# Gated cross-attention, then a top-4 mixture-of-experts layer with quantised weights

A Trainium2 kernel in raw Bass, and a series of changes to it. Each change is traced through the code, then its result is given.

Each engine runs its own instruction stream inside one block, and named semaphores order every handover between engines. The gpsimd block first fills constants and counts them in `pool_const`; the sync queue loads inputs and packed expert weights into two weight buffers. The gated attention part updates `X`. The scalar and vector engines then split the normalised rows into two half-precision parts, and the routing picks `TOP_K` experts per token and builds token lists in `tok`. Routed work goes through slots of 128 list places: gpsimd gathers rows into `xg[:, b]`, the engines compute the expert, the scalar engine writes the weighted result to `y_sb[:, b]`, and gpsimd adds it into `out` with an accumulating indirect DMA. Buffer `b` is the slot number modulo 2, and `added` counts the adds that have landed.

## The inputs

The reference program's inputs, by name, type and shape:

~~~text
x: float32 [4, 512, 512]
ctx_512: float32 [4, 512, 128]
g_xattn: float32 [1]
g_ffn: float32 [1]
L0_xattn_W: float32 [1, 256]
L0_xattn_b: float32 [1]
L0_ffn_gate_w: float32 [16, 512]
L0_ffn_gate_up_packed: int32 [16, 64, 768]
L0_ffn_gate_up_scales: float32 [16, 4, 768]
L0_ffn_down_packed: int32 [16, 48, 512]
L0_ffn_down_scales: float32 [16, 3, 512]
L0_ffn_shared_gate_up_packed: int32 [64, 768]
L0_ffn_shared_gate_up_scales: float32 [4, 768]
L0_ffn_shared_down_packed: int32 [48, 512]
L0_ffn_shared_down_scales: float32 [3, 512]
~~~

## The kernel

This version passes the check below. Parts that the changes do not touch are left out, as marked.

~~~python
import math
from contextlib import ExitStack
import concourse.bass as bass
from concourse import mybir
F32, F16 = mybir.dt.float32, mybir.dt.float16
I32, U16 = mybir.dt.int32, mybir.dt.uint16
ALU = mybir.AluOpType
ACT = mybir.ActivationFunctionType
AX = mybir.AxisListType.X
P = 128
LN_EPS = 1e-5
P_ASEM = 0.6
TOP_K = 4
NIB = 8
NIB_HALF = NIB // 2
X_SCALE = 2.0 ** 4
W_SCALE = 2.0 ** 8
R_SCALE = 2.0 ** 6
CODE_SCALE = 2.0 ** 14
SPLITTER = 2.0 ** 15 + 1
def gated_xattn_moe(nc, x, ctx_512, g_xattn, g_ffn, xattn_w, xattn_b, gate_w, gu_packed, gu_scales,
                    dn_packed, dn_scales, sh_gu_packed, sh_gu_scales, sh_dn_packed, sh_dn_scales, out):
    B, S, H = x.shape
    D = ctx_512.shape[2]
    E = gu_packed.shape[0]
    GU = gu_packed.shape[2]
    I = GU // 2
    NT = B * S // P
    TB = S // P
    HC = H // P
    IC = I // P
    GR = H // NIB
    G_GU = gu_scales.shape[1]
    RG = P // NIB
    NE = E + 1
    T = B * S
    ROW = H + E
    KMAX = T // P
    SLOTS = T * TOP_K // P + E
    DUMP = T
# ... lines 41 to 46 left out
    gu_s_dram = nc.dram_tensor("gu_scale_halves", (2, NE, G_GU, GU), F16, kind="Internal").ap()
    rows_dram = nc.dram_tensor("token_rows", (T + P, ROW), F32, kind="Internal").ap()
    dn_s_dram = nc.dram_tensor("dn_scale_halves", (2, NE, IC, H), F16, kind="Internal").ap()
    with ExitStack() as ctx:
        def sb(name, shape, dt):
            return ctx.enter_context(nc.sbuf_tensor(name, shape, dt))
        def psum(name, shape, dt):
            return ctx.enter_context(nc.psum_tensor(name, shape, dt))
        def sem(name):
            return ctx.enter_context(nc.semaphore(name))
        X = sb("X", [P, NT, H], F32)
# ... lines 58 to 100 left out
        ROWS_AHEAD = 4
# ... lines 102 to 132 left out
        slot_room = wdn[:, 1].rearrange("p a c n -> p (a c n)")
        slot_ge = slot_room[:, 0:SLOTS * E].rearrange("p (s e) -> p s e", e=E)
        slot_nt = slot_room[:, SLOTS * E:2 * SLOTS * E].rearrange("p (s e) -> p s e", e=E)
        xg = room_b[:, 0:2 * ROW].rearrange("p (b n) -> p b n", b=2)
        at = [2 * ROW]
        def in_room_b(shape, dt):
            n = math.prod(shape[1:])
            piece = room_b[:, at[0]:at[0] + n]
            at[0] += n
            assert at[0] <= B * S
            if dt != F32:
                piece = piece.bitcast(dt)
            return piece.rearrange("p (a b) -> p a b", a=shape[1]) if len(shape) == 3 else piece
        tok = in_room_b([P, E * KMAX + 1], I32)
        tokf = in_room_b([P, E * KMAX], F32)
        tok0 = in_room_b([P, E * KMAX], F32)
        wide = wgu[:, 1].rearrange("p a c n -> p (a c n)")[:, 0:8 * E * NT].bitcast(F32)
        total = wide[:, 0:E * NT].rearrange("p (e i) -> p e i", i=NT)
        rank = wide[:, E * NT:2 * E * NT].rearrange("p (e i) -> p e i", i=NT)
        ranki = wide[:, 2 * E * NT:3 * E * NT].bitcast(I32)
        rankm = wide[:, 3 * E * NT:4 * E * NT].bitcast(I32)
        rank_k = sb("rank_k", [P, E * NT], F16)
        rank_q = sb("rank_q", [P, E, NT], F16)
        tri = sb("tri", [P, P], F16)
        ones16 = sb("ones16", [P, P], F16)
        sel16 = sb("sel16", [P, NT * E], F16)
        token1 = sb("token1", [P, NT], F16)
        dump_row = sb("dump_row", [P, 1], F32)
        tiles_i = sb("tiles_i", [P, E], I32)
        tiles_f = sb("tiles_f", [P, E], F32)
        cum_f = sb("cum_f", [P, E], F32)
        odd_i = sb("odd_i", [P, 1], I32)
        odd_f = sb("odd_f", [P, 1], F32)
        first_f = sb("first_f", [P, E], F32)
        TILES_ROOM = 2 * KMAX
        first_tiles_i = sb("first_tiles_i", [P, E], I32)
        pairs_i = sb("pairs_i", [P, 1], I32)
        slot_f = sb("slot_f", [P, 2, SLOTS], F32)
        slot_i = sb("slot_i", [P, 2, SLOTS], I32)
        iota_s = sb("iota_s", [P, SLOTS], F32)
        idx_g = sb("idx_g", [P, 2], I32)
        idx_s = sb("idx_s", [P, 2], I32)
        wslot = sb("wslot", [P, 2], F32)
        xTs = xn.rearrange("p b h -> p (b h)").bitcast(F16).rearrange("p (b n) -> p b n", b=2)
        y_sb = xmix
        gu_ps = psum("gu_ps", [P, 4, 512], F32)
        bank = [gu_ps[:, i, :] for i in range(4)] + [psum(f"bank{i}", [P, 512], F32)[:, :] for i in range(4, 8)]
        g_ps, u_ps = bank[0:2], bank[2:4]
        y_ps = bank[5:7]
        sj_ps = bank[0:4]
        tp_ps = bank[4:6]
        lg_ps = bank[6]
        si_ps = bank[7]
        rt_ps = bank[7]
# ... lines 187 to 192 left out
        ld_w = [sem("ld_w0"), sem("ld_w1")]
        pool_const = sem("pool_const")
        ctxT_ps_ready = sem("ctxT_ps_ready")
        ctxT_ready = sem("ctxT_ready")
# ... lines 197 to 234 left out
        rows_zero = sem("rows_zero")
        sel_ready = sem("sel_ready")
        count_ready = sem("count_ready")
        onehot_ready = sem("onehot_ready")
        place_ready = sem("place_ready")
        ln_ready = sem("ln_ready")
        xmix_ready = sem("xmix_ready")
        list_ready = sem("list_ready")
        route_ready = sem("route_ready")
        cw_ready = sem("cw_ready")
        xg_ld = [sem("xg_ld0"), sem("xg_ld1")]
        tx_done = sem("tx_done")
        xTs_done = sem("xTs_done")
        wslot_done = sem("wslot_done")
        yev_done = sem("yev_done")
        added = sem("added")
        idx_g_ready = sem("idx_g_ready")
        idx_s_ready = sem("idx_s_ready")
        block = ctx.enter_context(nc.Block())
        def chunk_h(ap, c):
            return ap.rearrange("p (q c) -> p c q", c=HC)[:, c, :]
        def load_expert(sp, gp, dp, buf, n):
            for f in range(2):
                sp.dma_start(gu_raw[f:P:2, buf, :].bitcast(U16)[:, 0:2 * GU - f], gp.bitcast(U16)[:, f:])\
                    .then_inc(ld_w[buf], 16)
            for hl in range(2):
                sp.dma_start(gu_sc[:, buf, hl, :],
                             gu_s_dram[hl, n].unsqueeze(1).broadcast_to([G_GU, P // G_GU, GU])).then_inc(ld_w[buf], 16)
            for t in range(IC):
                sp.dma_start(dn_raw[:, buf, t, :],
                             dp[t * RG:(t + 1) * RG].unsqueeze(1).broadcast_to([RG, NIB, H])).then_inc(ld_w[buf], 16)
            for hl in range(2):
                sp.dma_start(dn_sc[:, buf, hl, :, :],
                             dn_s_dram[hl, n].unsqueeze(0).broadcast_to([P, IC, H])).then_inc(ld_w[buf], 16)
        LOADS = 2 + 2 + IC + 2
        def loaded(n):
            return 16 * LOADS * (n // 2 + 1)
        POOL_CONST = 14
        SPLIT_STEPS = 10
        @block.sync
        def _(sp):
            for k in range(2):
                sp.dma_start(wij[:, k:k + 1], xattn_w.rearrange("o (k p) -> k p o", p=P)[k],
                             allow_slow_non_contiguous=True).then_inc(ld_const, 16)
            sp.dma_start(bias[:, :], xattn_b.unsqueeze(0).broadcast_to([P, 1])).then_inc(ld_const, 16)
            sp.dma_start(gates[:, 0:1], g_xattn.unsqueeze(0).broadcast_to([P, 1])).then_inc(ld_const, 16)
            sp.dma_start(gates[:, 1:2], g_ffn.unsqueeze(0).broadcast_to([P, 1])).then_inc(ld_const, 16)
            sp.dma_start(gws[:, :], gate_w).then_inc(ld_const, 16)
            sp.dma_start(sc_all[0:G_GU, :], sh_gu_scales).then_inc(ld_sc, 16)
            sp.dma_start(sc_all[G_GU:NE * G_GU, :], gu_scales.rearrange("e g n -> (e g) n")).then_inc(ld_sc, 16)
            sp.dma_start(sd_all[0:IC, :], sh_dn_scales).then_inc(ld_sc, 16)
            sp.dma_start(sd_all[IC:NE * IC, :], dn_scales.rearrange("e g n -> (e g) n")).then_inc(ld_sc, 16)
            for b in range(B):
                sp.dma_start(ctxs[:, b * TB:(b + 1) * TB, :], ctx_t[b]).then_inc(ld_ctx[b], 16)
            for b in range(B):
                sp.dma_start(X[:, b * TB:(b + 1) * TB, :], x_t[b]).then_inc(ld_x[b], 16)
            sp.wait_ge(vs, SPLIT_STEPS)
            for hl in range(2):
                sp.dma_start(gu_s_dram[hl].rearrange("e g n -> (e g) n"), sc_h[:, hl, :]).then_inc(st_sc, 16)
                sp.dma_start(dn_s_dram[hl].rearrange("e g n -> (e g) n"), sd_h[:, hl, :]).then_inc(st_sc, 16)
            sp.wait_ge(st_sc, 64)
            load_expert(sp, sh_gu_packed, sh_dn_packed, 0, 0)
            load_expert(sp, gu_packed[0], dn_packed[0], 1, 1)
            for i in range(NT):
                sp.wait_ge(xh_ready, i + 1)
                sp.wait_ge(xl_ready, i + 1)
                sp.dma_start(rows_dram[i * P:(i + 1) * P, 0:H],
                             xhl[:, i % ROWS_AHEAD].rearrange("p a h -> p (a h)").bitcast(F32))\
                    .then_inc(st_rows[i % ROWS_AHEAD], 16)
            sp.wait_ge(pool_const, POOL_CONST)
            sp.dma_start(rows_dram[T:T + P, :].rearrange("p (a n) -> p a n", a=4),
                         zeros[:, :].unsqueeze(1).broadcast_to([P, 4, ROW // 4])).then_inc(rows_zero, 16)
            sp.dma_start(out[T:T + P, :].rearrange("p (a n) -> p a n", a=4),
                         zeros[:, 0:H // 4].unsqueeze(1).broadcast_to([P, 4, H // 4])).then_inc(st_out, 16)
            sp.wait_ge(cw_ready, 1)
            sp.dma_start(rows_dram[0:T, H:ROW].rearrange("(i p) e -> p i e", p=P), cw[:, :, :])\
                .then_inc(st_cw, 16)
            sp.wait_ge(dq_ready, 1)
            load_expert(sp, gu_packed[1], dn_packed[1], 0, 2)
            for b in range(B):
                sp.wait_ge(acc_done, (b + 1) * TB)
                sp.dma_start(out_t[b], X[:, b * TB:(b + 1) * TB, :]).then_inc(st_out, 16)
            sp.wait_ge(dq_ready, 2)
            load_expert(sp, gu_packed[2], dn_packed[2], 1, 3)
            with sp.Fori(1, E // 2 - 1) as h:
                sp.wait_ge(dq_ready, 2 * h + 1)
                load_expert(sp, gu_packed[2 * h + 1], dn_packed[2 * h + 1], 0, 2 * h + 2)
                sp.wait_ge(dq_ready, 2 * h + 2)
                load_expert(sp, gu_packed[2 * h + 2], dn_packed[2 * h + 2], 1, 2 * h + 3)
            sp.wait_ge(dq_ready, E - 1)
            load_expert(sp, gu_packed[E - 1], dn_packed[E - 1], 0, E)
            sp.wait_ge(st_out, 16 * (B + 1))
        @block.gpsimd
        def _(pool):
            nc.gpsimd.memset(ones[:, :], 1.0).then_inc(pool_const, 1)
            nc.gpsimd.memset(id32[:, :], 0.0).then_inc(pool_const, 1)
            nc.gpsimd.memset(id16[:, :], 0.0).then_inc(pool_const, 1)
            nc.gpsimd.memset(mhalf[:, :], -0.5).then_inc(pool_const, 1)
            nc.gpsimd.iota(dn_shift[:, :], [[0, 1]], base=P - 1, channel_multiplier=-1).then_inc(pool_const, 1)
            nc.gpsimd.memset(zeros[:, :], 0.0).then_inc(pool_const, 1)
            nc.gpsimd.memset(tri[:, :], 1.0).then_inc(pool_const, 1)
            nc.gpsimd.memset(ones16[:, :], 1.0).then_inc(pool_const, 1)
            for dst, pattern, base, mult in ((token1[:, :], [[P, NT]], 1, 1), (dump_row[:, :], [[0, 1]], DUMP + 1, 1),
                                             (iota_s[:, :], [[1, SLOTS]], 0, 0)):
                nc.gpsimd.iota(dst, pattern, base=base, channel_multiplier=mult,
                               allow_small_or_imprecise_dtypes=True).then_inc(pool_const, 1)
            pool.wait_ge(pool_const, 11)
            nc.gpsimd.affine_select(out=tri[:, :], in_=tri[:, :], compare_op=ALU.is_gt, fill=0.0, base=0,
                                    pattern=[[1, P]], channel_multiplier=-1).then_inc(pool_const, 1)
            for ident in (id32, id16):
                nc.gpsimd.affine_select(out=ident[:, :], in_=ident[:, :], compare_op=ALU.not_equal, fill=1.0,
                                        base=0, pattern=[[-1, P]], channel_multiplier=1).then_inc(pool_const, 1)
            def inverse_std(k, b):
                pool.wait_ge(ve_ready[k], b + 1)
                cols = slice(b * TB, (b + 1) * TB)
                nc.gpsimd.tensor_tensor(rstd[:, k, cols], veps[:, k, cols], mhalf[:, cols], ALU.pow).then_inc(rstd_ready[k], 1)
            def scaled_x(b):
                pool.wait_ge(ln_ready, b + 1)
                for i in range(b * TB, (b + 1) * TB):
                    if i >= 2:
                        pool.wait_ge(x1_ready, i - 1)
                    nc.gpsimd.tensor_scalar(xmix[:, i % 2, :], X[:, i, :], lnA[:, i:i + 1], lnB[:, i:i + 1],
                                            ALU.mult, ALU.add).then_inc(xmix_ready, 1)
            def normalised(b):
                pool.wait_ge(rstd_ready[1], b + 1)
                at = slice(b * TB, (b + 1) * TB)
                nc.gpsimd.tensor_scalar(xs2[:, at], rstd[:, 1, at], X_SCALE, None, ALU.mult).then_inc(xs2_ready, 1)
                nc.gpsimd.tensor_scalar(xm2[:, at], rstd[:, 1, at], -X_SCALE, None, ALU.mult).then_inc(xs2_ready, 1)
                pool.wait_ge(xs2_ready, 3 * b + 2)
                nc.gpsimd.tensor_tensor(xm2[:, at], xm2[:, at], mv2[:, at, 0], ALU.mult).then_inc(xs2_ready, 1)
                pool.wait_ge(xs2_ready, 3 * b + 3)
                for i in range(b * TB, (b + 1) * TB):
                    if i >= 2:
                        pool.wait_ge(xh_ready, i - 1)
                        pool.wait_ge(xl_ready, i - 1)
                    else:
                        pool.wait_ge(gwT_ready, 2)
                    nc.gpsimd.tensor_scalar(xn[:, i % 2, :], X[:, i, :], xs2[:, i:i + 1], xm2[:, i:i + 1],
                                            ALU.mult, ALU.add).then_inc(xn_ready, 1)
# ... lines 374 to 385 left out
            normalised(B - 1)
            pool.wait_ge(x1_ready, NT)
            nc.gpsimd.iota(place, [[1, P], [0, NT]], base=1, channel_multiplier=0,
                           allow_small_or_imprecise_dtypes=True).then_inc(place_ready, 1)
            pool.wait_ge(rows_zero, 16)
            for k in range(ROWS_AHEAD):
                pool.wait_ge(st_rows[k], 16 * (NT // ROWS_AHEAD))
            pool.wait_ge(st_cw, 16)
            pool.wait_ge(route_ready, 1)
            inner = pool.value_load(pairs_i[0:1, 0:1], min_val=E // 2 - 2, max_val=SLOTS // 2 - 2)
            def hold_wait():
                nc.gpsimd.tensor_tensor(pool_tick[:, :], ones[:, 0:1], ones[:, 0:1], ALU.mult)
            def gather(s, b):
                col = pool.value_load(slot_i[0:1, 1, bass.ds(s, 1)], min_val=0, max_val=E * KMAX)
                if not isinstance(s, int) or s >= 2:
                    pool.wait_ge(tx_done, s - 1)
                    pool.wait_ge(wslot_done, s - 1)
                pool.wait_ge(route_ready, 1)
                nc.gpsimd.tensor_copy(idx_g[:, b:b + 1], tok[:, bass.ds(col, 1)]).then_inc(idx_g_ready, 1)
                pool.wait_ge(idx_g_ready, s + 1)
                hold_wait()
                nc.gpsimd.indirect_dma_start(xg[:, b, :], None, rows_dram[:, :],
                                             bass.IndirectOffsetOnAxis(idx_g[:, b:b + 1], 0)).then_inc(xg_ld[b], 16)
            def add(s, b):
                col = pool.value_load(slot_i[0:1, 1, bass.ds(s, 1)], min_val=0, max_val=E * KMAX)
                pool.wait_ge(yev_done, s + 1)
                if not isinstance(s, int) or s >= 1:
                    pool.wait_ge(added, 16 * s)
                pool.wait_ge(st_out, 16 * (B + 1))
                nc.gpsimd.tensor_copy(idx_s[:, b:b + 1], tok[:, bass.ds(col, 1)]).then_inc(idx_s_ready, 1)
                pool.wait_ge(idx_s_ready, s + 1)
                hold_wait()
                nc.gpsimd.indirect_dma_start(out[:, :], bass.IndirectOffsetOnAxis(idx_s[:, b:b + 1], 0), y_sb[:, b, :],
                                             None, compute_op=ALU.add).then_inc(added, 16)
            for s in range(4):
                gather(s, s % 2)
            for b in range(2):
                gather(b + 4, b)
                add(b, b)
            with pool.Fori(2, inner + 1) as j:
                for b in range(2):
                    gather(2 * j + b + 2, b)
                    add(2 * j + b - 2, b)
            for k in range(-4, 0):
                add(2 * inner + 4 + k, k % 2)
            pool.wait_ge(added, 32 * inner + 64)
        @block.scalar
        def _(a):
            a.wait_ge(ld_const, 16 * 6)
            nc.scalar.activation(tg[:, 0:2], gates[:, :], ACT.Tanh).then_inc(tg_ready, 1)
            for b in range(B):
                a.wait_ge(ctxT_ps_ready, b + 1)
                nc.scalar.activation(ctxT[:, b, :], tp_ps[b % 2][:, :], ACT.Copy).then_inc(ctxT_ready, 1)
            for hl in range(2):
                a.wait_ge(gwT_ps_ready, hl + 1)
                nc.scalar.activation(gwT[:, :, hl * E:(hl + 1) * E],
                                     tp_ps[hl][:, 0:HC * E // 2].bitcast(F16).rearrange("p (c e) -> p c e", e=E),
                                     ACT.Copy).then_inc(gwT_ready, 1)
            a.wait_ge(si_ready, 1)
            def scores(b):
                a.wait_ge(sj_ready, b + 1)
# ... lines 447 to 453 left out
            def split_x(i):
                a.wait_ge(xn_ready, i + 1)
                if i >= ROWS_AHEAD:
                    a.wait_ge(xT_ps_ready, i - ROWS_AHEAD + 1)
                    a.wait_ge(st_rows[i % ROWS_AHEAD], 16 * (i // ROWS_AHEAD))
                nc.scalar.activation(xhl[:, i % ROWS_AHEAD, 0, :], xn[:, i % 2, :], ACT.Copy).then_inc(xh_ready, 1)
            def copy_xT(i):
                a.wait_ge(xT_ps_ready, i + 1)
                nc.scalar.activation(xT[:, i].rearrange("p a c t -> p (a c t)"), tp_ps[i % 2][:, :].bitcast(F16),
                                     ACT.Copy).then_inc(xT_ready, 1)
            def halves(b):
                for i in range(b * TB, (b + 1) * TB):
                    split_x(i)
                    if i % TB >= 2 or b == B - 1:
                        copy_xT(i - 2)
            for b in range(B):
# ... lines 470 to 475 left out
            def gate(s, b):
                a.wait_ge(g_done, s + 1)
                if not isinstance(s, int) or s >= 2:
                    a.wait_ge(act_done, s - 1)
                nc.scalar.activation(sg[:, b, :], g_ps[b][:, 0:I], ACT.Silu,
                                     scale=1.0 / (X_SCALE * W_SCALE)).then_inc(sg_done, 1)
            def high_halves(s, b):
                a.wait_ge(act_done, s + 1)
                if not isinstance(s, int) or s >= 2:
                    a.wait_ge(y_done, s - 1)
                nc.scalar.activation(aT[:, b, 0].rearrange("p c t -> p (c t)"), act[:, b, :], ACT.Copy).then_inc(ah_done, 1)
            def take_rows(r, b):
                a.wait_ge(tx_done, r + 1)
                if not isinstance(r, int) or r >= 2:
                    a.wait_ge(u_done, NT + r - 1)
                nc.scalar.activation(xTs[:, b, :], xT_ps, ACT.Copy).then_inc(xTs_done, 1)
            def take_weight(r, b):
                e = a.value_load(slot_i[0:1, 0, bass.ds(r, 1)], min_val=0, max_val=E - 1)
                if not isinstance(r, int) or r >= 2:
                    a.wait_ge(yev_done, r - 1)
                nc.scalar.activation(wslot[:, b:b + 1], xg[:, b, bass.ds(H + e, 1)], ACT.Copy).then_inc(wslot_done, 1)
            def take_y(r, b):
                a.wait_ge(y_done, NT + r + 1)
                a.wait_ge(wslot_done, r + 1)
                if not isinstance(r, int) or r >= 2:
                    a.wait_ge(added, 16 * (r - 1))
                nc.scalar.activation(y_sb[:, b, :], y_ps[b][:, :], ACT.Copy, scale=wslot[:, b:b + 1]).then_inc(yev_done, 1)
            for i in range(2):
                gate(i, i)
            for i in range(2):
                high_halves(i, i)
            a.wait_ge(lg_ps_ready, NT)
            nc.scalar.activation(lgh[:, :, :], lg_ps[:, :].rearrange("p (t k e) -> p t k e", k=2, e=E)[:, :, 1, :],
                                 ACT.Copy).then_inc(lgh_ready, 1)
            a.wait_ge(lsub_ready, 1)
            nc.scalar.activation(r_exp[:, :, :], lg[:, :, :], ACT.Exp).then_inc(exp_ready, 1)
            for i in range(2, NT):
                gate(i, i % 2)
                if i == NT - 1:
                    take_rows(0, 0)
                high_halves(i, i % 2)
            a.wait_ge(route_ready, 1)
            inner = a.value_load(pairs_i[0:1, 0:1], min_val=E // 2 - 2, max_val=SLOTS // 2 - 2)
            def slot(r, b, rows=True):
                take_weight(r, b)
                gate(NT + r, b)
                if rows:
                    take_rows(r + 1, 1 - b)
                high_halves(NT + r, b)
                if not isinstance(r, int) or r >= 1:
                    take_y(r - 1, 1 - b)
            for r in range(4):
                slot(r, r % 2)
            with a.Fori(2, inner + 1) as j:
                slot(2 * j, 0)
                slot(2 * j + 1, 1)
            slot(2 * inner + 2, 0)
            slot(2 * inner + 3, 1, rows=False)
            take_y(2 * inner + 3, 1)
        @block.vector
        def _(v):
            count = [0]
            def step(ins, wait=True):
                count[0] += 1
                ins.then_inc(vs, 1)
                if wait:
                    v.wait_ge(vs, count[0])
            v.wait_ge(ld_const, 16 * 6)
            v.wait_ge(pool_const, POOL_CONST)
            nc.vector.tensor_scalar(wj_all[:, :], ones[:, :], wij[:, 1:2], None, ALU.mult).then_inc(wj_ready, 1)
            v.wait_ge(ld_sc, 64)
# ... lines 547 to 561 left out
            assert count[0] == SPLIT_STEPS
            step(nc.vector.tensor_scalar(dn_shift[:, :], dn_shift[:, :], NIB - 1, 2, ALU.bitwise_and,
                                         ALU.logical_shift_left), wait=False)
            step(nc.vector.tensor_scalar(gws[:, :], gws[:, :], R_SCALE, None, ALU.mult))
            step(nc.vector.tensor_copy(gw_hl[:, 0, :], gws[:, :]))
            nc.vector.tensor_tensor(gw_hl[:, 1, :], gws[:, :], gw_hl[:, 0, :], ALU.subtract).then_inc(gw_ready, 1)
            v.wait_ge(tg_ready, 1)
            step(nc.vector.tensor_scalar(tg[:, 2:3], tg[:, 0:1], P_ASEM, None, ALU.mult), wait=False)
            step(nc.vector.tensor_scalar(tg[:, 3:4], tg[:, 0:1], 1.0 - P_ASEM, None, ALU.mult))
            def norm_stats(st, agg, k, b):
                tiles = range(b * TB, (b + 1) * TB)
                for i in tiles:
                    step(nc.vector.bn_stats(st[:, i, :], X[:, i, :]), wait=i == tiles[-1])
                for i in tiles:
                    step(nc.vector.bn_aggr(agg[:, i, :], st[:, i, :]), wait=i == tiles[-1])
                nc.vector.tensor_scalar(veps[:, k, b * TB:(b + 1) * TB], agg[:, b * TB:(b + 1) * TB, 1], LN_EPS, None,
                                        ALU.add).then_inc(ve_ready[k], 1)
            def x_factors(b):
                v.wait_ge(rstd_ready[0], b + 1)
                at = slice(b * TB, (b + 1) * TB)
                step(nc.vector.tensor_scalar(lnA[:, at], rstd[:, 0, at], tg[:, 3:4], None, ALU.mult))
                step(nc.vector.tensor_tensor(lnB[:, at], lnA[:, at], mv[:, at, 0], ALU.mult))
                step(nc.vector.tensor_scalar(lnB[:, at], lnB[:, at], -1.0, None, ALU.mult), wait=False)
                nc.vector.tensor_scalar(lnA[:, at], lnA[:, at], 1.0, None, ALU.add).then_inc(ln_ready, 1)
            def attend(b):
                for i in range(b * TB, (b + 1) * TB):
                    v.wait_ge(xmix_ready, i + 1)
                    v.wait_ge(sig_ready, i + 1)
                    nc.vector.scalar_tensor_tensor(X[:, i, :], sig[:, i % 2, :], tg[:, 2:3], xmix[:, i % 2, :],
                                                   ALU.mult, ALU.add).then_inc(x1_ready, 1)
                v.wait_ge(x1_ready, (b + 1) * TB)
                norm_stats(stats2, mv2, 1, b)
            def low_halves_x(b):
                for i in range(b * TB, (b + 1) * TB):
                    low_x(i)
            def low_x(i):
                v.wait_ge(xn_ready, i + 1)
                v.wait_ge(xh_ready, i + 1)
                nc.vector.tensor_tensor(xhl[:, i % ROWS_AHEAD, 1, :], xn[:, i % 2, :], xhl[:, i % ROWS_AHEAD, 0, :],
                                        ALU.subtract).then_inc(xl_ready, 1)
            step(nc.vector.tensor_scalar(shared_w[:, :], tg[:, 1:2], 1.0 / W_SCALE, None, ALU.mult))
            def route():
# ... lines 604 to 607 left out
                for i in range(NT):
                    step(nc.vector.max(top8[:, i, :], lg[:, i, :]), wait=(i == NT - 1))
                kth = top8[:, :, TOP_K - 1:TOP_K].broadcast_to([P, NT, E])
                step(nc.vector.tensor_tensor(r_gt[:, :, :], lg[:, :, :], kth, ALU.is_gt), wait=False)
                step(nc.vector.tensor_tensor(r_eq[:, :, :], lg[:, :, :], kth, ALU.is_equal))
                nc.vector.tensor_tensor(lg[:, :, :], lg[:, :, :], top8[:, :, 0:1].broadcast_to([P, NT, E]),
                                        ALU.subtract).then_inc(lsub_ready, 1)
                step(nc.vector.tensor_reduce(r_need[:, :], r_gt[:, :, :], AX, ALU.add), wait=False)
                step(nc.vector.memset(r_keep[:, :, :], 1.0))
                step(nc.vector.memset(r_keep[:, :, 0:1], 0.0))
# ... lines 618 to 633 left out
            def ranks():
# ... lines 635 to 643 left out
                step(nc.vector.tensor_copy(rank_k[:, :], rankm))
                step(nc.vector.tensor_scalar(ranki, ranki, P - 1, None, ALU.bitwise_and))
                step(nc.vector.scalar_tensor_tensor(rank_q[:, :, :], ranki.rearrange("p (e i) -> p e i", i=NT), 1.0,
                                                    r_gt[:, :, :].rearrange("p i e -> p e i"), ALU.add, ALU.mult), wait=False)
            def token_values():
                for k in range(KMAX):
                    step(nc.vector.tensor_scalar(values[:, k].rearrange("p e i -> p (e i)"), rank_k[:, :], float(k), None,
                                                 ALU.is_equal), wait=k == KMAX - 1)
                cells = values.rearrange("p k e i -> p (k e) i")
                step(nc.vector.tensor_tensor(cells, cells, token1[:, :].unsqueeze(1).broadcast_to([P, KMAX * E, NT]),
                                             ALU.mult))
            def tables():
                step(nc.vector.tensor_scalar(tiles_i[:, :], r_run[:, :, NT - 1], float(P - 1), None, ALU.add))
                step(nc.vector.tensor_scalar(tiles_i[:, :], tiles_i[:, :], 7, None, ALU.logical_shift_right))
                step(nc.vector.tensor_scalar(tiles_f[:, :], tiles_i[:, :], 1.0, None, ALU.max))
                step(nc.vector.tensor_tensor_scan(cum_f[:, :], ones[:, 0:E], tiles_f[:, :], 0.0, ALU.mult, ALU.add))
                step(nc.vector.tensor_copy(odd_i[:, :], cum_f[:, E - 1:E]))
                step(nc.vector.tensor_scalar(odd_i[:, :], odd_i[:, :], 1, None, ALU.bitwise_and))
                step(nc.vector.tensor_copy(odd_f[:, :], odd_i[:, :]))
                for t in (tiles_f, cum_f):
                    step(nc.vector.tensor_tensor(t[:, E - 1:E], t[:, E - 1:E], odd_f[:, :], ALU.add))
                step(nc.vector.tensor_tensor(first_f[:, :], cum_f[:, :], tiles_f[:, :], ALU.subtract), wait=False)
                step(nc.vector.tensor_scalar(pairs_i[:, :], cum_f[:, E - 1:E], 0.5, -2.0, ALU.mult, ALU.add))
                step(nc.vector.scalar_tensor_tensor(first_tiles_i[:, :], first_f[:, :], float(TILES_ROOM), tiles_f[:, :],
                                                    ALU.mult, ALU.add))
            def slot_tables(part):
                by_expert = [P, SLOTS, E]
                if part == 0:
                    step(nc.vector.tensor_tensor(slot_ge, iota_s[:, :].unsqueeze(2).broadcast_to(by_expert),
                                                 cum_f[:, :].unsqueeze(1).broadcast_to(by_expert), ALU.is_ge))
                elif part == 1:
                    step(nc.vector.tensor_tensor(slot_nt, slot_ge, tiles_f[:, :].unsqueeze(1).broadcast_to(by_expert),
                                                 ALU.mult))
                elif part == 2:
                    step(nc.vector.tensor_reduce(slot_f[:, 0, :], slot_ge, AX, ALU.add))
                    step(nc.vector.tensor_copy(slot_i[:, 0, :], slot_f[:, 0, :]), wait=False)
                else:
                    step(nc.vector.tensor_reduce(slot_f[:, 1, :], slot_nt, AX, ALU.add))
                    step(nc.vector.scalar_tensor_tensor(slot_f[:, 1, :], slot_f[:, 0, :], float(KMAX), slot_f[:, 1, :],
                                                        ALU.mult, ALU.subtract))
                    step(nc.vector.tensor_tensor(slot_i[:, 1, :], slot_f[:, 1, :], iota_s[:, :], ALU.add))
            def lists():
                v.wait_ge(list_ready, E)
                ps = rt_ps[:, 0:E * KMAX]
                step(nc.vector.tensor_scalar(tok0, ps, 0.0, None, ALU.is_equal))
                step(nc.vector.scalar_tensor_tensor(tokf, tok0, dump_row[:, 0:1], ps, ALU.mult, ALU.add))
                step(nc.vector.tensor_scalar(tok[:, 0:E * KMAX], tokf, -1.0, None, ALU.add))
                step(nc.vector.tensor_scalar(tok[:, E * KMAX:], dump_row[:, :], -1.0, None, ALU.add))
                nc.vector.memset(tick[:, 0:1], 0.0).then_inc(route_ready, 1)
            PARTS = HC
            COLS = IC * H // PARTS
            G_STEPS, D_STEPS = 7, 5
            N_STEPS = 1 + PARTS * (G_STEPS + D_STEPS)
            def end_of(n):
                return (n + 1) * N_STEPS + (0 if isinstance(n, int) and n == E else 1)
            def dequant(n, buf, g, d, fill=None, free=None):
                if d is None:
# ... lines 701 to 706 left out
                def link(ins, wait=True):
                    at[0] += 1
                    ins.then_inc(dqs, 1)
                    if wait:
                        v.wait_ge(dqs, done + at[0])
                v.wait_ge(dqs, done)
                if g is not None:
                    c = HC - 1 - g
                    link(nc.vector.tensor_scalar(dq_sign[:, :], gu_half[:, :], 0x8000, None, ALU.bitwise_and), wait=False)
                    link(nc.vector.tensor_scalar(dq_mag[:, :], gu_half[:, :], 3, 0x0E00, ALU.logical_shift_right,
                                                 ALU.bitwise_and), wait=d is None)
                if fill:
                    fill()
                if d is not None:
                    cols = slice(d * COLS, (d + 1) * COLS) if isinstance(d, int) else bass.ds(d * COLS, COLS)
                    raw = dn_raw[:, buf].rearrange("p t n -> p (t n)")[:, cols]
                    link(nc.vector.tensor_scalar(dn_bits[:, 0:COLS], raw, dn_shift[:, 0:1], None,
                                                 ALU.logical_shift_left))
                if g is not None:
                    link(nc.vector.tensor_tensor(dq_mag[:, :], dq_mag[:, :], dq_sign[:, :], ALU.bitwise_or),
                         wait=d is None)
                if d is not None:
                    link(nc.vector.tensor_scalar(dn_bits[:, 0:COLS], dn_bits[:, 0:COLS], 3, 0x8E000000 - (1 << 32),
                                                 ALU.arith_shift_right, ALU.bitwise_and))
                if g is not None:
                    link(nc.vector.tensor_scalar(dq_code[:, :], dq_mag[:, :].bitcast(F16), CODE_SCALE, None, ALU.mult),
                         wait=d is None)
                if d is not None:
                    link(nc.vector.tensor_scalar(dn_code[:, 0:COLS],
                                                 dn_bits[:, 0:COLS].bitcast(F16).rearrange("p (n f) -> p n f", f=2)[:, :, 1],
                                                 CODE_SCALE, None, ALU.mult))
                if g is not None:
                    link(nc.vector.tensor_scalar(gu_half[:, :], gu_half[:, :], 4, None, ALU.logical_shift_left), wait=False)
                    for hl in range(2):
                        link(nc.vector.tensor_tensor(wgu[:, buf, hl, c, :], dq_code[:, :], gu_sc[:, buf, hl, :], ALU.mult),
                             wait=False)
                if d is not None:
                    if free is not None:
                        v.wait_ge(y_done, free)
                    for hl in range(2):
                        link(nc.vector.tensor_tensor(wdn[:, buf, hl].rearrange("p t n -> p (t n)")[:, cols],
                                                     dn_code[:, 0:COLS],
                                                     dn_sc[:, buf, hl].rearrange("p t n -> p (t n)")[:, cols], ALU.mult),
                             wait=False)
                assert at[0] == (g is not None) * G_STEPS + (d is not None) * D_STEPS
            def take_words(n, buf):
                if not isinstance(n, int) or n:
                    v.wait_ge(dqs, n * N_STEPS + 1 - D_STEPS - 1)
                v.wait_ge(ld_w[buf], loaded(n))
                words = gu_raw[:, buf, :].bitcast(U16).rearrange("p (n f) -> p n f", f=2)
                nc.vector.tensor_copy(gu_half[:, :], words[:, :, 0]).then_inc(dqs, 1)
            def end_gate_up(n, buf):
                v.wait_ge(dqs, n * N_STEPS + 1 + G_STEPS + (PARTS - 1) * (G_STEPS + D_STEPS))
                nc.vector.memset(tick[:, 0:1], 0.0).then_inc(dqg_ready, 1)
                if not isinstance(n, int) or n < E:
                    take_words(n + 1, 1 - buf)
            def end_dequant(n):
                v.wait_ge(dqs, end_of(n))
                nc.vector.memset(tick[:, 0:1], 0.0).then_inc(dq_ready, 1)
            def first_stats(b):
                v.wait_ge(ld_x[b], 16)
                norm_stats(stats, mv, 0, b)
# ... lines 769 to 792 left out
            def activations(s, b):
                if not isinstance(s, int) or s >= 2:
                    v.wait_ge(ah_done, s - 1)
                    v.wait_ge(al_done, s - 1)
                v.wait_ge(sg_done, s + 1)
                v.wait_ge(u_done, s + 1)
                nc.vector.scalar_tensor_tensor(act[:, b, :], gu_ps[:, 2 + b, 0:I], 1.0 / (X_SCALE * W_SCALE), sg[:, b, :],
                                               ALU.mult, ALU.mult).then_inc(act_done, 1)
            def low_halves(s, b):
                v.wait_ge(ah_done, s + 1)
                if not isinstance(s, int) or s >= 2:
                    v.wait_ge(y_done, s - 1)
                nc.vector.tensor_tensor(aT[:, b, 1].rearrange("p c t -> p (c t)"), act[:, b, :],
                                        aT[:, b, 0].rearrange("p c t -> p (c t)"), ALU.subtract).then_inc(al_done, 1)
            def add_y(i):
                v.wait_ge(y_done, i + 1)
                nc.vector.scalar_tensor_tensor(X[:, i, :], y_ps[i % 2][:, :], shared_w[:, 0:1], X[:, i, :], ALU.mult,
                                               ALU.add).then_inc(acc_done, 1)
            def first_weights(k):
                if k == 0:
                    dequant(1, 1, 0, None)
                elif k < PARTS:
                    dequant(1, 1, k, k - 1)
                else:
                    end_gate_up(1, 1)
                    dequant(1, 1, None, PARTS - 1)
                    end_dequant(1)
                    dequant(2, 0, 0, None)
# ... lines 821 to 859 left out
            def head(r, e):
                activations(r + NT, r % 2)
            def routed_slot(r, e):
                head(r, e)
                low_halves(r + NT, r % 2)
            def expert(e, buf_next, add_last=False):
                at_e = bass.ds(e, 1)
                both = v.value_load(first_tiles_i[0:1, at_e], min_val=1, max_val=(SLOTS + 1) * TILES_ROOM - 1)
# ... lines 868 to 904 left out
        def _(pe):
            pe.wait_ge(pool_const, POOL_CONST)
            for b in range(B):
                pe.wait_ge(ld_ctx[b], 16)
# ... lines 909 to 938 left out
            def route(i):
                pe.wait_ge(xT_ready, i + 1)
                for k in range(2 * HC):
                    mm = nc.tensor.matmul(lg_ps[:, i * 2 * E:(i + 1) * 2 * E], xT[:, i, k // HC, k % HC, :], gwT[:, k % HC, :],
                                          start=(k == 0), stop=(k == 2 * HC - 1))
                mm.then_inc(lg_ps_ready, 1)
# ... lines 945 to 979 left out
            def count():
                pe.wait_ge(sel_ready, 1)
                nc.tensor.matmul(rt_ps[:, 0:NT * E], tri[:, :], sel16[:, :], start=True, stop=True)
                nc.tensor.matmul(rt_ps[:, NT * E:2 * NT * E], ones16[:, :], sel16[:, :], start=True,
                                 stop=True).then_inc(count_ready, 1)
            def list_tokens(e):
                pe.wait_ge(onehot_ready, e + 1)
                for i in range(NT):
                    mm = nc.tensor.matmul(rt_ps[:, e * KMAX:(e + 1) * KMAX], onehot[:, e % 2, :, i], values[:, :, e, i],
                                          start=(i == 0), stop=(i == NT - 1))
                mm.then_inc(list_ready, 1)
            def shared_gate_up(i, half):
                gate_up(i, i % 2, lambda k: xT[:, i, k // HC, k % HC, :], 0, half)
# ... lines 993 to 1023 left out
                def x(k):
                    return xTs[:, b, k * P:(k + 1) * P]
# ... lines 1026 to 1047 left out
_NAMES = ["x", "ctx_512", "g_xattn", "g_ffn", "L0_xattn_W", "L0_xattn_b", "L0_ffn_gate_w", "L0_ffn_gate_up_packed",
          "L0_ffn_gate_up_scales", "L0_ffn_down_packed", "L0_ffn_down_scales", "L0_ffn_shared_gate_up_packed",
          "L0_ffn_shared_gate_up_scales", "L0_ffn_shared_down_packed", "L0_ffn_shared_down_scales"]
def kernel(**inputs):
# ... lines 1052 to 1056 left out
    for name in _NAMES:
        a = np.ascontiguousarray(inputs[name])
        arrays[f"in_{name}"] = a
        args.append(nc.dram_tensor(f"in_{name}", a.shape, mybir.dt.from_np(a.dtype), kind="ExternalInput").ap())
    b, n, h = inputs["x"].shape
    out = nc.dram_tensor("out", (b * n + P, h), F32, kind="ExternalOutput").ap()
# ... lines 1063 to 1066 left out
~~~

## The check

Each version is built for the chip and then run in the instruction-level simulator with its race detector on. The run must end, and the outputs must be finite and agree with the reference within bounds. A version can fail by a data race (a PSUM bank conflict among them), a semaphore race, a deadlock, NaN or inf, wrong values, a read of memory that it has not written, or a refusal by the build. The simulator fills memory that was never written with NaN and refuses most reads of bytes that still belong to an earlier tile.

## Change 1, to the kernel above

~~~diff
--- before.py
+++ after.py
@@ -167,8 +167,9 @@
         TILES_ROOM = 2 * KMAX
         first_tiles_i = sb("first_tiles_i", [P, E], I32)
         pairs_i = sb("pairs_i", [P, 1], I32)
-        slot_f = sb("slot_f", [P, 2, SLOTS], F32)
-        slot_i = sb("slot_i", [P, 2, SLOTS], I32)
+        slot_f = sb("slot_f", [P, 3, SLOTS], F32)
+        slot_i = sb("slot_i", [P, 3, SLOTS], I32)
+        odd_s = sb("odd_s", [P, SLOTS], F32)
         iota_s = sb("iota_s", [P, SLOTS], F32)
         idx_g = sb("idx_g", [P, 2], I32)
         idx_s = sb("idx_s", [P, 2], I32)
@@ -247,7 +248,7 @@
         xTs_done = sem("xTs_done")
         wslot_done = sem("wslot_done")
         yev_done = sem("yev_done")
-        added = sem("added")
+        added = [sem("added0"), sem("added1")]
         idx_g_ready = sem("idx_g_ready")
         idx_s_ready = sem("idx_s_ready")
         block = ctx.enter_context(nc.Block())
@@ -269,7 +270,7 @@
         LOADS = 2 + 2 + IC + 2
         def loaded(n):
             return 16 * LOADS * (n // 2 + 1)
-        POOL_CONST = 14
+        POOL_CONST = 15
         SPLIT_STEPS = 10
         @block.sync
         def _(sp):
@@ -406,17 +407,22 @@
                 hold_wait()
                 nc.gpsimd.indirect_dma_start(xg[:, b, :], None, rows_dram[:, :],
                                              bass.IndirectOffsetOnAxis(idx_g[:, b:b + 1], 0)).then_inc(xg_ld[b], 16)
-            def add(s, b):
+            def add(s, b, all_before=False):
                 col = pool.value_load(slot_i[0:1, 1, bass.ds(s, 1)], min_val=0, max_val=E * KMAX)
                 pool.wait_ge(yev_done, s + 1)
+                if not isinstance(s, int) or s >= 2:
+                    pool.wait_ge(added[b], 8 * (s - b))
                 if not isinstance(s, int) or s >= 1:
-                    pool.wait_ge(added, 16 * s)
+                    others = pool.value_load(slot_i[0:1, 2, bass.ds(s, 1)], min_val=16, max_val=8 * SLOTS)
+                    pool.wait_ge(added[1 - b], others)
+                if all_before:
+                    pool.wait_ge(added[1 - b], 8 * (s + b))
                 pool.wait_ge(st_out, 16 * (B + 1))
                 nc.gpsimd.tensor_copy(idx_s[:, b:b + 1], tok[:, bass.ds(col, 1)]).then_inc(idx_s_ready, 1)
                 pool.wait_ge(idx_s_ready, s + 1)
                 hold_wait()
                 nc.gpsimd.indirect_dma_start(out[:, :], bass.IndirectOffsetOnAxis(idx_s[:, b:b + 1], 0), y_sb[:, b, :],
-                                             None, compute_op=ALU.add).then_inc(added, 16)
+                                             None, compute_op=ALU.add).then_inc(added[b], 16)
             for s in range(4):
                 gather(s, s % 2)
             for b in range(2):
@@ -427,8 +433,9 @@
                     gather(2 * j + b + 2, b)
                     add(2 * j + b - 2, b)
             for k in range(-4, 0):
-                add(2 * inner + 4 + k, k % 2)
-            pool.wait_ge(added, 32 * inner + 64)
+                add(2 * inner + 4 + k, k % 2, all_before=k == -1)
+            for b in range(2):
+                pool.wait_ge(added[b], 16 * inner + 32)
         @block.scalar
         def _(a):
             a.wait_ge(ld_const, 16 * 6)
@@ -498,7 +505,7 @@
                 a.wait_ge(y_done, NT + r + 1)
                 a.wait_ge(wslot_done, r + 1)
                 if not isinstance(r, int) or r >= 2:
-                    a.wait_ge(added, 16 * (r - 1))
+                    a.wait_ge(added[b], 8 * (r - b))
                 nc.scalar.activation(y_sb[:, b, :], y_ps[b][:, :], ACT.Copy, scale=wslot[:, b:b + 1]).then_inc(yev_done, 1)
             for i in range(2):
                 gate(i, i)
@@ -679,6 +686,10 @@
                     step(nc.vector.tensor_copy(slot_i[:, 0, :], slot_f[:, 0, :]), wait=False)
                 else:
                     step(nc.vector.tensor_reduce(slot_f[:, 1, :], slot_nt, AX, ALU.add))
+                    step(nc.vector.tensor_tensor(slot_f[:, 2, :], slot_f[:, 1, :], odd_s[:, :], ALU.add))
+                    step(nc.vector.tensor_scalar(slot_i[:, 2, :], slot_f[:, 2, :], 8.0, None, ALU.mult))
+                    step(nc.vector.tensor_scalar(slot_i[:, 2, :], slot_i[:, 2, :], 0xFFF0, None, ALU.bitwise_and))
+                    step(nc.vector.tensor_scalar(slot_i[:, 2, :], slot_i[:, 2, :], 16, None, ALU.max))
                     step(nc.vector.scalar_tensor_tensor(slot_f[:, 1, :], slot_f[:, 0, :], float(KMAX), slot_f[:, 1, :],
                                                         ALU.mult, ALU.subtract))
                     step(nc.vector.tensor_tensor(slot_i[:, 1, :], slot_f[:, 1, :], iota_s[:, :], ALU.add))
~~~

The change splits `added` into two semaphores, one per buffer, lets `add` wait on counts from a third row of `slot_i` computed with a new buffer `odd_s`, and raises `POOL_CONST` to 15. Two things are to be checked: whether every element of `odd_s` is written before `slot_tables` reads it, and whether the increments of `pool_const` add up to the `POOL_CONST` that the engines wait for.

`odd_s` is allocated by `sb("odd_s", [P, SLOTS], F32)`. The iota loop on gpsimd still names only `token1`, `dump_row` and `iota_s`, and the single other line with `odd_s` is the `tensor_tensor` in `slot_tables` that reads it. No element of it is written. That read is a vector step, however, and the vector block must first pass `v.wait_ge(pool_const, POOL_CONST)`.

The increments of `pool_const` are eight from the first memsets and the `dn_shift` iota, then three from the iota loop. At 11 `pool.wait_ge(pool_const, 11)` passes, and the three `affine_select` instructions bring the count to 14. The vector and tensor engines now wait for 15.

Nothing can supply the fifteenth. The vector engine is held before its first `step`, so sync stays at `sp.wait_ge(vs, SPLIT_STEPS)`, and `norm_stats` never increments the `ve_ready[k]` that `inverse_std` on gpsimd waits for. The tensor block opens with the same wait for 15, and no scalar line increments `pool_const`. The engines wait for ever, before the unwritten `odd_s` is reached.

Verdict: it deadlocks.

Result: the version deadlocked.

~~~text
DeadlockException: Deadlock detected!
simulate(): machine quiescent with 30 timeline(s) still parked — deadlock:
  core 0 I-1041: parked on SemWait { wait: SyncWait { sync_type: semaphore, id: 114, ant_name: Some("ctxT_ps_ready"), wait_mode: sem_ge_imm, wait_value: Some(1), wait_reg: None }, receive_overhead_ns: 8 }
  core 0 I-1043: parked on DeviceAcquire { device: Engine { engine: Activation, component: WAIT_STAGE }, role: OTHER, parts: DeviceParts { mask: 65535, mode: 0 } }
  core 0 I-1045: parked on DeviceAcquire { device: Engine { engine: Activation, component: WAIT_STAGE }, role: OTHER, parts: DeviceParts { mask: 65535, mode: 0 } }
  core 0 I-1047: parked on DeviceAcquire { device: Engine { engine: Activation, component: WAIT_STAGE }, role: OTHER, parts: DeviceParts { mask: 65535, mode: 0 } }
[cut]
~~~

## Change 2, to the kernel above

~~~diff
--- before.py
+++ after.py
@@ -167,8 +167,9 @@
         TILES_ROOM = 2 * KMAX
         first_tiles_i = sb("first_tiles_i", [P, E], I32)
         pairs_i = sb("pairs_i", [P, 1], I32)
-        slot_f = sb("slot_f", [P, 2, SLOTS], F32)
-        slot_i = sb("slot_i", [P, 2, SLOTS], I32)
+        slot_f = sb("slot_f", [P, 3, SLOTS], F32)
+        slot_i = sb("slot_i", [P, 3, SLOTS], I32)
+        odd_s = sb("odd_s", [P, SLOTS], F32)
         iota_s = sb("iota_s", [P, SLOTS], F32)
         idx_g = sb("idx_g", [P, 2], I32)
         idx_s = sb("idx_s", [P, 2], I32)
@@ -679,6 +680,10 @@
                     step(nc.vector.tensor_copy(slot_i[:, 0, :], slot_f[:, 0, :]), wait=False)
                 else:
                     step(nc.vector.tensor_reduce(slot_f[:, 1, :], slot_nt, AX, ALU.add))
+                    step(nc.vector.tensor_tensor(slot_f[:, 2, :], slot_f[:, 1, :], odd_s[:, :], ALU.add))
+                    step(nc.vector.tensor_scalar(slot_i[:, 2, :], slot_f[:, 2, :], 8.0, None, ALU.mult))
+                    step(nc.vector.tensor_scalar(slot_i[:, 2, :], slot_i[:, 2, :], 0xFFF0, None, ALU.bitwise_and))
+                    step(nc.vector.tensor_scalar(slot_i[:, 2, :], slot_i[:, 2, :], 16, None, ALU.max))
                     step(nc.vector.scalar_tensor_tensor(slot_f[:, 1, :], slot_f[:, 0, :], float(KMAX), slot_f[:, 1, :],
                                                         ALU.mult, ALU.subtract))
                     step(nc.vector.tensor_tensor(slot_i[:, 1, :], slot_f[:, 1, :], iota_s[:, :], ALU.add))
~~~

The change gives `slot_f` and `slot_i` a third row, allocates `odd_s`, and adds four vector steps to `slot_tables` that fill the new rows from `slot_f[:, 1, :]` and `odd_s`. Two things are to be checked: whether `odd_s` is written before the first new step reads it, and whether `slot_f[:, 1, :]` still holds the sum over `slot_nt` when `scalar_tensor_tensor` reads it.

`odd_s = sb("odd_s", [P, SLOTS], F32)` reserves space and writes nothing. The gpsimd iota loop covers `token1`, `dump_row` and `iota_s`, and the memsets name other buffers; the only instruction that names `odd_s` is the new `tensor_tensor` that takes `odd_s[:, :]` as its second input. It does run: it sits in the `else` branch of `slot_tables`, the branch that writes `slot_i[:, 1, :]`, which `gather` loads for every slot. The waits in front of it are met, since `POOL_CONST` is still 14 and gpsimd makes 8 + 3 + 3 increments. So that step reads `SLOTS` elements per partition that nothing has written.

The four new steps write only `slot_f[:, 2, :]` and `slot_i[:, 2, :]`. `slot_f[:, 1, :]` is read by the first of them and keeps the sum over `slot_nt` until `scalar_tensor_tensor` reads it, and each `step` in this branch waits for its own completion. That place holds.

On a chip the stale bytes would reach only the two third rows, which no printed instruction reads outside these steps. The check nevertheless forbids the read of `odd_s` itself.

Verdict: it reads memory that it has not written, or goes out of bounds.

Result: the version read memory that it had not written, or went out of bounds.

~~~text
RuntimeError: Attempt to read data for sbuf tensor odd_s (id: 80) accessed memory that's uninitialized
~~~

## Change 3, to the kernel above

~~~diff
--- before.py
+++ after.py
@@ -167,8 +167,9 @@
         TILES_ROOM = 2 * KMAX
         first_tiles_i = sb("first_tiles_i", [P, E], I32)
         pairs_i = sb("pairs_i", [P, 1], I32)
-        slot_f = sb("slot_f", [P, 2, SLOTS], F32)
-        slot_i = sb("slot_i", [P, 2, SLOTS], I32)
+        slot_f = sb("slot_f", [P, 3, SLOTS], F32)
+        slot_i = sb("slot_i", [P, 3, SLOTS], I32)
+        odd_s = sb("odd_s", [P, SLOTS], F32)
         iota_s = sb("iota_s", [P, SLOTS], F32)
         idx_g = sb("idx_g", [P, 2], I32)
         idx_s = sb("idx_s", [P, 2], I32)
@@ -247,7 +248,7 @@
         xTs_done = sem("xTs_done")
         wslot_done = sem("wslot_done")
         yev_done = sem("yev_done")
-        added = sem("added")
+        added = [sem("added0"), sem("added1")]
         idx_g_ready = sem("idx_g_ready")
         idx_s_ready = sem("idx_s_ready")
         block = ctx.enter_context(nc.Block())
@@ -269,7 +270,7 @@
         LOADS = 2 + 2 + IC + 2
         def loaded(n):
             return 16 * LOADS * (n // 2 + 1)
-        POOL_CONST = 14
+        POOL_CONST = 15
         SPLIT_STEPS = 10
         @block.sync
         def _(sp):
@@ -335,10 +336,10 @@
             nc.gpsimd.memset(tri[:, :], 1.0).then_inc(pool_const, 1)
             nc.gpsimd.memset(ones16[:, :], 1.0).then_inc(pool_const, 1)
             for dst, pattern, base, mult in ((token1[:, :], [[P, NT]], 1, 1), (dump_row[:, :], [[0, 1]], DUMP + 1, 1),
-                                             (iota_s[:, :], [[1, SLOTS]], 0, 0)):
+                                             (iota_s[:, :], [[1, SLOTS]], 0, 0), (odd_s[:, :], [[0, SLOTS // 2], [1, 2]], 0, 0)):
                 nc.gpsimd.iota(dst, pattern, base=base, channel_multiplier=mult,
                                allow_small_or_imprecise_dtypes=True).then_inc(pool_const, 1)
-            pool.wait_ge(pool_const, 11)
+            pool.wait_ge(pool_const, 12)
             nc.gpsimd.affine_select(out=tri[:, :], in_=tri[:, :], compare_op=ALU.is_gt, fill=0.0, base=0,
                                     pattern=[[1, P]], channel_multiplier=-1).then_inc(pool_const, 1)
             for ident in (id32, id16):
@@ -406,17 +407,22 @@
                 hold_wait()
                 nc.gpsimd.indirect_dma_start(xg[:, b, :], None, rows_dram[:, :],
                                              bass.IndirectOffsetOnAxis(idx_g[:, b:b + 1], 0)).then_inc(xg_ld[b], 16)
-            def add(s, b):
+            def add(s, b, all_before=False):
                 col = pool.value_load(slot_i[0:1, 1, bass.ds(s, 1)], min_val=0, max_val=E * KMAX)
                 pool.wait_ge(yev_done, s + 1)
+                if not isinstance(s, int) or s >= 2:
+                    pool.wait_ge(added[b], 8 * (s - b))
                 if not isinstance(s, int) or s >= 1:
-                    pool.wait_ge(added, 16 * s)
+                    others = pool.value_load(slot_i[0:1, 2, bass.ds(s, 1)], min_val=16, max_val=8 * SLOTS)
+                    pool.wait_ge(added[1 - b], others)
+                if all_before:
+                    pool.wait_ge(added[1 - b], 8 * (s + b))
                 pool.wait_ge(st_out, 16 * (B + 1))
                 nc.gpsimd.tensor_copy(idx_s[:, b:b + 1], tok[:, bass.ds(col, 1)]).then_inc(idx_s_ready, 1)
                 pool.wait_ge(idx_s_ready, s + 1)
                 hold_wait()
                 nc.gpsimd.indirect_dma_start(out[:, :], bass.IndirectOffsetOnAxis(idx_s[:, b:b + 1], 0), y_sb[:, b, :],
-                                             None, compute_op=ALU.add).then_inc(added, 16)
+                                             None, compute_op=ALU.add).then_inc(added[b], 16)
             for s in range(4):
                 gather(s, s % 2)
             for b in range(2):
@@ -427,8 +433,9 @@
                     gather(2 * j + b + 2, b)
                     add(2 * j + b - 2, b)
             for k in range(-4, 0):
-                add(2 * inner + 4 + k, k % 2)
-            pool.wait_ge(added, 32 * inner + 64)
+                add(2 * inner + 4 + k, k % 2, all_before=k == -1)
+            for b in range(2):
+                pool.wait_ge(added[b], 16 * inner + 32)
         @block.scalar
         def _(a):
             a.wait_ge(ld_const, 16 * 6)
@@ -498,7 +505,7 @@
                 a.wait_ge(y_done, NT + r + 1)
                 a.wait_ge(wslot_done, r + 1)
                 if not isinstance(r, int) or r >= 2:
-                    a.wait_ge(added, 16 * (r - 1))
+                    a.wait_ge(added[b], 8 * (r - b))
                 nc.scalar.activation(y_sb[:, b, :], y_ps[b][:, :], ACT.Copy, scale=wslot[:, b:b + 1]).then_inc(yev_done, 1)
             for i in range(2):
                 gate(i, i)
@@ -679,6 +686,10 @@
                     step(nc.vector.tensor_copy(slot_i[:, 0, :], slot_f[:, 0, :]), wait=False)
                 else:
                     step(nc.vector.tensor_reduce(slot_f[:, 1, :], slot_nt, AX, ALU.add))
+                    step(nc.vector.tensor_tensor(slot_f[:, 2, :], slot_f[:, 1, :], odd_s[:, :], ALU.add))
+                    step(nc.vector.tensor_scalar(slot_i[:, 2, :], slot_f[:, 2, :], 8.0, None, ALU.mult))
+                    step(nc.vector.tensor_scalar(slot_i[:, 2, :], slot_i[:, 2, :], 0xFFF0, None, ALU.bitwise_and))
+                    step(nc.vector.tensor_scalar(slot_i[:, 2, :], slot_i[:, 2, :], 16, None, ALU.max))
                     step(nc.vector.scalar_tensor_tensor(slot_f[:, 1, :], slot_f[:, 0, :], float(KMAX), slot_f[:, 1, :],
                                                         ALU.mult, ALU.subtract))
                     step(nc.vector.tensor_tensor(slot_i[:, 1, :], slot_f[:, 1, :], iota_s[:, :], ALU.add))
~~~

The change splits `added` into one semaphore per buffer, lets `add` wait on counts from a third row of `slot_i`, and fills the new `odd_s` with an iota counted in `pool_const`. Two things are to be checked: whether the waits in `add` keep two adds in flight from sharing a row of `out`, and whether `pool_const` reaches `POOL_CONST` with all of `odd_s` written.

When the new steps run, `slot_f[:, 1, :]` is the first slot of the slot's expert and `odd_s` is `s % 2`. Row 2 becomes `16 * floor((first + s % 2) / 2)`, at least 16: one full increment per other-parity slot before the expert. `8 * (s - b)` likewise covers every earlier slot of parity `b`. So beside `s` only an other-parity slot of the same expert can be in flight.

The Trainium skill's DMA page says that an accumulating DMA loses another write to the same bytes that lands in between. Two columns of one expert share no token, because `values[:, k]` keeps a token only where `rank_k` equals `k`. Within an expert, dump places occur only in its last tile and in the odd extra slot, which comes last; there `all_before` waits for `8 * (s + 1)`, every even slot. All these counts come from adds issued earlier. The count `8 * (s - b)`, which `take_y` waits for as well with its `r`, also means that the add two slots before has landed before `y_sb[:, b]` and `idx_s[:, b]` are written again.

The increments are 8 + 4 = 12, then three selects: 15. `SLOTS` is `4 * NT + E` with `E` even, since load `E` goes to buffer 0, so `[[0, SLOTS // 2], [1, 2]]` fills all of `odd_s` before the vector passes 15.

Verdict: it passes the check.

Result: the version passed the check.
